# A change to a kernel

A Trainium2 kernel in raw Bass. Each change is traced through the code before it is run; then its result is given, and at the end why.

## The inputs

From the reference program:

~~~python
kernel_name = 'mk_flamingo_gated_d4_seqx_r8_c46f9c'
~~~

The reference program's inputs, by name, type and shape:

~~~text
x: float32 [8, 256, 128]
ctx_1024: float32 [8, 256, 128]
mask_BxS2_ik0: int32 [8, 256]
g_xattn: float32 [4]
g_ffn: float32 [4]
L0_xattn_Wq: float32 [128, 128]
L0_xattn_bq: float32 [128]
L0_xattn_Wk: float32 [128, 128]
L0_xattn_bk: float32 [128]
L0_xattn_Wv: float32 [128, 128]
L0_xattn_bv: float32 [128]
L0_xattn_Wo: float32 [128, 128]
L0_xattn_bo: float32 [128]
L0_ffn_base_w: float32 [128, 128]
L0_ffn_base_b: float32 [128]
L0_ffn_lora_A: float32 [8, 128, 16]
L0_ffn_lora_B: float32 [8, 16, 128]
L0_ffn_router_w: float32 [8, 128]
L0_ffn_router_b: float32 [8]
L1_xattn_Wq: float32 [128, 128]
L1_xattn_Wk: float32 [128, 128]
L1_xattn_Wv: float32 [128, 128]
L1_xattn_bv: float32 [128]
L1_xattn_Wo: float32 [128, 128]
L1_xattn_bo: float32 [128]
L1_ffn_router_w: float32 [64, 128]
L1_ffn_e_bias: float32 [64]
L1_ffn_Wg: float32 [64, 128, 64]
L1_ffn_Wu: float32 [64, 128, 64]
L1_ffn_Wd: float32 [64, 64, 128]
L1_ffn_SWg: float32 [128, 128]
L1_ffn_SWu: float32 [128, 128]
L1_ffn_SWd: float32 [128, 128]
L2_xattn_w_q: float32 [128, 128]
L2_xattn_w_k: float32 [128, 128]
L2_xattn_w_v: float32 [128, 128]
L2_xattn_w_o: float32 [128, 128]
L2_ffn_router_w: float32 [128, 14]
L2_ffn_w1: float32 [14, 128, 256]
L2_ffn_b1: float32 [14, 256]
L2_ffn_w2: float32 [14, 256, 128]
L2_ffn_b2: float32 [14, 128]
L3_xattn_Wq: float32 [128, 128]
L3_xattn_Wk: float32 [128, 128]
L3_xattn_Wv: float32 [128, 128]
L3_xattn_Wo: float32 [128, 128]
L3_xattn_bq: float32 [128]
L3_xattn_bk: float32 [128]
L3_xattn_bv: float32 [128]
L3_xattn_bo: float32 [128]
L3_ffn_q_w: float32 [128, 128]
L3_ffn_q_b: float32 [128]
L3_ffn_k_w: float32 [128, 64]
L3_ffn_k_b: float32 [64]
L3_ffn_v_w: float32 [128, 64]
L3_ffn_v_b: float32 [64]
L3_ffn_o_w: float32 [128, 128]
L3_ffn_o_b: float32 [128]
L3_ffn_router_w: float32 [128, 8]
L3_ffn_router_b: float32 [8]
L3_ffn_w1: float32 [8, 128, 256]
L3_ffn_b1: float32 [8, 256]
L3_ffn_w2: float32 [8, 256, 128]
L3_ffn_b2: float32 [8, 128]
~~~

## The kernel

This version passes the check below. Parts that the changes do not touch are left out, as marked.

~~~python
from contextlib import ExitStack
import concourse.bass as bass
from concourse import mybir
F32 = mybir.dt.float32
F16 = mybir.dt.float16
BF16 = mybir.dt.bfloat16
I32 = mybir.dt.int32
ACT = mybir.ActivationFunctionType
ALU = mybir.AluOpType
AX = mybir.AxisListType
P = 128
B, S, D = 8, 256, 128
T = B * S
NT = T // P
CH = 512
NC = T // CH
H, DH = 16, 8
EPS = 1e-5
BIG = float(2.0 ** 100)
# ... lines 20 to 26 left out
    dict(causal="incl", keymask=True, dk=8, dv=8, gate=0),
    dict(causal="strict", keymask=False, dk=8, dv=8, gate=1),
    dict(causal=None, keymask=True, dk=8, dv=8, gate=2),
    dict(causal="incl", keymask=False, dk=8, dv=8, gate=3),
    dict(causal=None, keymask=False, dk=4, dv=4, gate=None),
]
MOE = [
    dict(E=8, J=1, f=ACT.Identity),
    dict(E=64, J=32, f=ACT.Silu),
    dict(E=14, J=28, f=ACT.Gelu),
    dict(E=8, J=16, f=ACT.Gelu),
# ... lines 38 to 42 left out
W_OFF, n = {}, 0
for _l in range(5):
    for _k in "qkvo":
        W_OFF[_k, _l] = n
        n += D
for _k in ("base", "loraA", "loraB"):
    W_OFF[_k] = n
# ... lines 50 to 53 left out
W_N = n
C_OFF, n = {}, 0
for _l in range(5):
    for _k in "qk":
        C_OFF[_k, _l] = n
# ... lines 59 to 66 left out
C_N = C_OFF["zero"] + 4
R_OFF, n = {}, 0
for _l in range(5):
    for _k in "vo":
        R_OFF[_k, _l] = n
        n += D
for _k, _w in (("base", D), (("r", 0), 8), (("r", 3), 8), ("ebias", 64), ("g", 8)):
    R_OFF[_k] = n
    n += _w
R_N = n
# ... lines 77 to 82 stand in the diff
        def sb(name, shape, dt=F32):
            return ctx.enter_context(nc.sbuf_tensor(name, shape, dt))
        def sem(name):
            return ctx.enter_context(nc.semaphore(name))
        ps = ctx.enter_context(nc.psum_tensor("ps", [P, 8, CH], F32))
        x = sb("x", [P, NT * D])
        xn = sb("xn", [P, NT * D])
        xnT = sb("xnT", [P, T])
        ctxT = sb("ctxT", [P, T])
        ao = sb("ao", [P, T])
        xh = ao[:].bitcast(F16).rearrange("p (a t) -> p a t", a=2)
        wp = sb("wp", [P, W_N])
        wf = sb("wf", [P, WF])
        cols = sb("cols", [P, C_N])
        rows = sb("rows", [P, R_N])
        b2 = sb("b2", [28, 2, D])
        b2h = sb("b2h", [28, 2, 2, D], F16)
        ident = sb("ident", [P, P])
# ... lines 101 to 107 stand in the diff
        V = sb("V", [P, NT, H, VW])
        stats = sb("stats", [P, NT, 6])
        mom = sb("mom", [P, 6, NT])
        rstd = sb("rstd", [P, NT])
        neghalf = sb("neghalf", [P, NT])
        top = sb("top", [P, NT, 8])
        small = sb("small", [P, 4, NT, 8])
        coefT = sb("coefT", [P, T], F16)
        biasrow = coefT[0:H, :]
        Qs = sb("Qs", [P, 4, 4, S], F16)
        Ks = sb("Ks", [P, 4, 4, S], F16)
# ... lines 119 to 123 left out
        work = sb("work", [P, 5248])
# ... lines 125 to 133 left out
        hparts = work[:, 2048:4096].bitcast(F16).rearrange("p (r k c) -> p r k c", r=4, k=2)
        yT = work[:, 4096:4608]
        scrQ = nc.dram_tensor("scrQ", [4, 32, 4, T], F16, kind="Internal").ap()
        scrK = nc.dram_tensor("scrK", [4, 32, 4, T], F16, kind="Internal").ap()
        scrC = nc.dram_tensor("scrC", [64, T], F32, kind="Internal").ap()
        crows = xn[0:64, :].rearrange("p (c k) -> p c k", c=NC)
        cwide = Qs[:].rearrange("p b a t -> p (b a t)").bitcast(F32).rearrange("p (k c) -> p k c", k=4)
        wsem = [sem(f"experts_loaded{l}") for l in range(4)]
        s_coef = sem("coefs_written")
        crows_late = Ks[:].rearrange("p b a t -> p (b a t)").bitcast(F32)[0:64, :].rearrange("p (c k) -> p c k", c=NC)
# ... lines 144 to 149 stand in the diff
        for l in range(4):
# ... lines 151 to 156 stand in the diff
            else:
                expert_stage(nc, st, sem, l)
        with nc.Block() as block:
            @block.sync
            def _(sp):
                sp.dma_start(out.rearrange("b (t p) d -> p (b t) d", p=P),
                             x[:].rearrange("p (t d) -> p t d", d=D)).then_inc(s_out, 16)
                sp.wait_ge(s_out, 16)
class StageSemaphores:
    COUNT = 44
# ... lines 167 to 169 left out
        self.first = []
# ... lines 171 to 174 left out
    def next_stage(self):
        for s in self.open:
            self.nc.release_semaphore(s)
        last = range(self.first[self.turn], self.first[self.turn] + self.COUNT)
        self.open, self.used, self.turn = [], 0, 1 - self.turn
        return last
    def __call__(self, name):
        assert self.used < self.COUNT
        s = self.nc.alloc_semaphore(name=name, num=self.first[self.turn] + self.used)
# ... lines 184 to 186 left out
def bc(ap, shape):
    return ap.to_broadcast(shape)
def setup_stage(nc, st, dr, sem):
    ps, x, wp, cols, rows, b2 = (st[k] for k in ("ps", "x", "wp", "cols", "rows", "b2"))
    ao, ctxT, ident, work, xnT = st["ao"], st["ctxT"], st["ident"], st["work"], st["xnT"]
    maskrow, mask16 = work[0:1, 2048:4096].bitcast(I32), work[0:16, 4096:4224].bitcast(I32)
    keeprow = xnT[0:1, 0:1024].bitcast(BF16)
    ones = xnT[0:1, 1024:1088].bitcast(BF16)
    keep16 = xnT[0:16, 1088:1216]
    qrows, krows = st["sel"][0:32, 0:T], st["sel"][0:28, T:2 * T]
    s_in = sem("set_loaded")
    s_mask = sem("set_masks_loaded")
    s_keys = sem("set_key_masks_loaded")
    s_ctx, s_x = sem("set_ctx_loaded"), sem("set_x_loaded")
# ... lines 201 to 206 stand in the diff
        def _(sp):
            sp.dma_start(ao[:].rearrange("p (t d) -> p t d", d=D),
                         dr["ctx"].rearrange("b (t p) d -> p (b t) d", p=P)).then_inc(s_ctx, 16)
            sp.dma_start(ident[:], dr["ident"]).then_inc(s_ctx, 16)
            sp.dma_start(maskrow, dr["mask"].rearrange("b (o s) -> o (b s)", o=1)).then_inc(s_keys, 16)
# ... lines 212 to 217 stand in the diff
            sp.dma_start(b2[:], dr["b2"].rearrange("a e d -> e a d")).then_inc(s_in, 16)
            sp.wait_ge(s_qrows, 1)
            sp.wait_ge(s_krows, 1)
            for i in range(4):
                sp.dma_start(st["scrQ"][i, 24:32].rearrange("r a t -> (r a) t"), qrows).then_inc(st["s_const"], 16)
                sp.dma_start(st["scrK"][i, 25:32].rearrange("r a t -> (r a) t"), krows).then_inc(st["s_const"], 16)
        @block.tensor
        def _(pe):
            pe.wait_ge(s_ctx, 32)
            for c in range(NC):
                for k in range(4):
                    t = 4 * c + k
                    ins = pe.transpose(ps[:, c, k * P:(k + 1) * P], ao[:, t * D:(t + 1) * D], ident[:])
                ins.then_inc(s_t, 1)
            pe.wait_ge(s_kept, 2)
            for c in range(NC):
# ... lines 234 to 244 stand in the diff
            pool.wait_ge(s_var, 1)
            pool.tensor_tensor(st["rstd"][:], st["mom"][:, 5, :], st["neghalf"][:], ALU.pow)
        @block.scalar
        def _(act):
            for i in range(4):
                r = slice(32 * i, 32 * i + 32)
                for odd in range(2):
                    act.dma_start(st["maskf"][r, odd], dr["causal"].rearrange(
                        "(c r two) m k -> two r c m k", c=2, two=2)[odd]).then_inc(s_mask, 16)
                    act.dma_start(st["placef"][r, odd], dr["ident"].rearrange(
                        "(c r two) k -> two r c k", c=2, two=2)[odd]).then_inc(s_mask, 16)
            for c in range(NC):
                act.wait_ge(s_t, c + 1)
                act.copy(ctxT[:, c * CH:(c + 1) * CH], ps[:, c, :]).then_inc(s_copied, 1)
            for c in range(NC):
                act.wait_ge(s_spread, c + 1)
                act.copy(st["keep"][:, c * CH:(c + 1) * CH], ps[:, 4 + c, :])
            act.wait_ge(s_in, 64)
            act.activation(st["gate"][:], rows[:, R_OFF["g"]:R_OFF["g"] + 8], ACT.Tanh)
        @block.vector
        def _(dve):
# ... lines 266 to 268 left out
            dve.memset(st["sel"][0:4, 0:T], HALF).then_inc(s_qrows, 1)
# ... lines 270 to 279 left out
            dve.tensor_scalar(st["placef"][:, 1], st["placef"][:, 1], float(2.0 ** -40), None,
                              ALU.mult).then_inc(s_scaled, 1)
            dve.drain()
            for kind in range(3):
                dve.scalar_tensor_tensor(st["maskq"][:, :, kind, :], even[:, :, 2 - kind, :], 1.0 / BIG,
                                         odd[:, :, 2 - kind, :], ALU.mult, ALU.add)
            dve.wait_ge(s_x, 16)
            for c in range(NC):
                chunk_statistics(nc, st, dve, c)
# ... lines 289 to 294 stand in the diff
            dve.tensor_tensor(st["b2h"][:, 1], b2[:], st["b2h"][:, 0], ALU.subtract)
def chunk_statistics(nc, st, dve, c):
    for t in range(4 * c, 4 * c + 4):
        dve.bn_stats(st["stats"][:, t, :], st["x"][:, t * D:(t + 1) * D])
FIRST_TILES, LAST_TILES = slice(0, 12), slice(12, 16)
def variance(nc, st, dve, at, s_var):
    stats, mom = st["stats"], st["mom"]
# ... lines 302 to 310 left out
    dve.scalar_tensor_tensor(mom[:, 5, at], mom[:, 3, at], 0.25, mom[:, 2, at], ALU.mult, ALU.add).then_inc(s_var, 1)
def added_chunk(nc, st, dve, c, s_var):
    dve.drain()
    chunk_statistics(nc, st, dve, c)
    if c == NC - 2:
        variance(nc, st, dve, FIRST_TILES, s_var)
    if c == NC - 1:
        variance(nc, st, dve, LAST_TILES, s_var)
def inverse_deviation(st, pool, s_var):
    for n, at in enumerate((FIRST_TILES, LAST_TILES)):
        pool.wait_ge(s_var, n + 1)
        pool.tensor_tensor(st["rstd"][:, at], st["mom"][:, 5, at], st["neghalf"][:, at], ALU.pow)
def apply_norm(st, dve, c, s_xn):
    for t in range(4 * c, 4 * c + 4):
        tile = slice(t * D, (t + 1) * D)
        ins = dve.tensor_scalar(st["xn"][:, tile], st["x"][:, tile], st["mom"][:, 4, t:t + 1],
                                st["rstd"][:, t:t + 1], ALU.subtract, ALU.mult)
    ins.then_inc(s_xn, 1)
def turn_normed(st, pe, c, bank, s_xn, s_xt):
    pe.wait_ge(s_xn, c + 1)
    for k in range(4):
        t = 4 * c + k
        ins = pe.transpose(st["ps"][:, bank, k * P:(k + 1) * P], st["xn"][:, t * D:(t + 1) * D], st["ident"][:])
    ins.then_inc(s_xt, 1)
def copy_normed(st, act, c, bank, s_xt, s_xc):
    act.wait_ge(s_xt, c + 1)
    act.copy(st["xnT"][:, c * CH:(c + 1) * CH], st["ps"][:, bank, :]).then_inc(s_xc, 1)
# ... lines 338 to 341 left out
def load_experts(nc, st, sp, l, dr):
    for i, k in enumerate(("wg", "wu", "wd") if l == 1 else ("w1", "w2")):
        n = MOE[l]["cols"]
        sp.dma_start(st["wf"][:, i * n:(i + 1) * n], dr[f"L{l}_{k}"]).then_inc(st["wsem"][l], 16)
# ... lines 346 to 366 left out
PARTS = [("k", 0), ("k", 1), ("q", 0), ("k", 2), ("q", 1), ("k", 3), ("q", 2), ("q", 3)]
def attention_stage(nc, st, sem, a, dr):
    ended = sem.next_stage()
    own = a == 4
    att = ATT[a]
    causal, masked = att["causal"], att["keymask"]
    ps, wp, cols, rows, V, kf, parts, biasrow = (
        st[k] for k in ("ps", "wp", "cols", "rows", "V", "kf", "parts", "biasrow"))
    Qs, Ks, prob, ao, outT, rsum, xnT = (st[k] for k in ("Qs", "Ks", "prob", "ao", "outT", "rsum", "xnT"))
    maskq, place, bmax, mx, mxT, ident = (st[k] for k in ("maskq", "place", "bmax", "mx", "mxT", "ident"))
    x, wf, whi, keep = (st[k] for k in ("x", "wf", "whi", "keep"))
# ... lines 378 to 384 left out
    s_xn, s_xt, s_xc, s_var = (sem(f"p{a}_{k}") for k in ("xn", "xt", "xc", "var"))
    projected, high, low, low_masked, kept = (
        sem(f"p{a}_{k}") for k in ("projected", "high", "low", "low_masked", "kept"))
    written = [sem(f"p{a}_written{k}") for k in range(4)]
# ... lines 389 to 397 left out
    turned = sem(f"a{a}_turned")
    o_turned, o_copied, o_projected = (sem(f"o{a}_{k}") for k in ("turned", "copied", "projected"))
    layer, first_unit, cut, origin = SPLIT[a]
    wsem = st["wsem"][layer]
# ... lines 402 to 418 left out
    with nc.Block() as block:
        @block.tensor
        def _(pe):
            def project(p):
                kind, c = PARTS[p]
# ... lines 424 to 449 left out
            def row_piece(n, i, j):
                slot, at, r = where(n, i)
                bank = 2 * (ROWS_AT[n] % 2) + i
                M, q, k = ps[:, bank, :], Qs[r, slot, at, :], Ks[r, slot, at, :]
# ... lines 454 to 457 left out
                else:
                    c = j - 2
                    kind = maskq[r, c, 0:2, 64 * c:128] if causal == "strict" else \
# ... lines 461 to 465 left out
            def score_piece(m, i, j):
                slot, at, r = where(m, i)
                bank = 4 + (2 * m + i) % 3
                M, q, k = ps[:, bank, :], Qs[r, slot, at, :], Ks[r, slot, at, :]
# ... lines 470 to 615 left out
        def _(dve):
# ... lines 617 to 668 left out
            def add_output(c):
# ... lines 670 to 688 left out
                xc = x[:, c * CH:(c + 1) * CH]
                dve.scalar_tensor_tensor(xc, fresh, st["gate"][:, a:a + 1], xc, ALU.mult, ALU.add)
# ... lines 691 to 715 left out
        def _(pool):
            pool.sem_clear(ended)
            for p in range(len(PARTS)):
                if by_pool(p):
                    pool.wait_ge(high, p + 1)
                    pool.tensor_tensor(parts[:, p % 4, 1, :], kf[:, PARTS[p][1], :], parts[:, p % 4, 0, :],
                                       ALU.subtract).then_inc(low_masked, 1)
            wparts = wf[:].bitcast(F16).rearrange("p (c two) -> p two c", two=2)
            for u in range(NUNIT):
# ... lines 725 to 732 left out
                pool.tensor_scalar(to.rearrange("p a q i -> p a i q"),
                                   bm[:, :, 0:2].rearrange("p (a i) q -> p a i q", a=2), 1.0 / HALF, None,
                                   ALU.mult).then_inc(max_ready, 1)
                if u < first_unit:
                    continue
                if u == first_unit:
                    pool.wait_ge(wsem, 16 * MOE[layer]["mats"])
                at = slice(origin + cut * (u - first_unit),
                           min(origin + cut * (u - first_unit + 1), MOE[layer]["mats"] * MOE[layer]["cols"]))
                part = whi[:, 0:at.stop - at.start]
# ... lines 743 to 751 left out
        def _(sp):
            def write(p):
                kind, c = PARTS[p]
                scr, groups = {"k": (st["scrK"], (0, 2, 1)), "q": (st["scrQ"], (0, 1, 2))}[kind]
                tokens = slice(c * CH, (c + 1) * CH)
                for n, g in enumerate(groups):
# ... lines 758 to 761 left out
                    sp.dma_start(scr[:, 8 * g:8 * g + 8, :, tokens].rearrange("i d a t -> (d a) i t"),
                                 parts[:, p % 4, n // 2, :]).then_inc(written[p % 4], 16)
            def load(b):
                for kind in "kq":
                    p = PARTS.index((kind, b // 2))
                    sp.wait_ge(written[p % 4], 48 * (p // 4 + 1))
# ... lines 768 to 781 left out
            write(6)
            load(3)
            write(7)
            def maxima(u):
                sp.wait_ge(max_turned, u + 1)
                b, half = u // 2, u % 2
                rows_of = Qs[25:128:32, b % 4, 2 * half:2 * half + 2, :].rearrange("i a (c b r) -> i b (a c) r", c=2, b=4)
                for k in range(4):
# ... lines 790 to 797 stand in the diff
                    b = (n - 19) // 8 + 4
                    for i in range(2):
                        sp.wait_ge(scored[i], 8 * (b - 3))
                    load(b)
            maxima(NUNIT - 1)
            for k in range(2):
                sp.wait_ge(max_in[k], 64 * (NUNIT // 2))
def route_stage(nc, st, sem, l, dr):
    ended = sem.next_stage()
    ps, xnT, wp, rows, rt, top, small, coef = (
        st[k] for k in ("ps", "xnT", "wp", "rows", "rt", "top", "small", "coef"))
    E = MOE[l]["E"]
    own = l == 3
    s_xn, s_xt, s_xc = (sem(f"r{l}_{k}") for k in ("xn", "xt", "xc"))
    s_l, s_d, s_a, s_c, s_t = (sem(f"r{l}_{k}") for k in ("logits", "shifted", "exps", "coefs", "turned"))
    lg = ps[:, 0:2, :].rearrange("p b c -> p (b c)")[:, 0:NT * E].rearrange("p (t e) -> p t e", e=E)
    A, Bf, Cf, Df = (rt[:, i, :, 0:E] for i in range(4))
    xh = st["xh"]
    s_xh = sem(f"r{l}_x_first")
    s_copied = sem(f"r{l}_rows_copied")
    s_rows = sem(f"r{l}_rows_turned")
    crows = st["crows"] if l == 1 else st["crows_late"]
    def wide(v, e=E):
        return bc(v.rearrange("p (t o) -> p t o", o=1), [P, NT, e])
    with nc.Block() as block:
        @block.sync
        def _(sp):
            if l >= 1:
                for c in range(NC):
                    sp.wait_ge(s_copied, c + 1)
                    sp.dma_start(st["scrC"][0:E, c * CH:(c + 1) * CH], crows[0:E, c, :]).then_inc(st["s_coef"], 16)
        @block.tensor
        def _(pe):
            if not own:
                for c in range(NC):
                    turn_normed(st, pe, c, 4 + c, s_xn, s_xt)
            for t in range(NT):
                if not own and t % 4 == 0:
                    pe.wait_ge(s_xc, t // 4 + 1)
                ins = pe.matmul(lg[:, t, :], xnT[:, t * P:(t + 1) * P], wp[:, W_OFF["r", l]:W_OFF["r", l] + E],
                                start=True, stop=True)
            ins.then_inc(s_l, 1)
            pe.wait_ge(s_c, 1)
            if l >= 1:
                for t in range(NT):
                    ins = pe.transpose(ps[0:E, 4 + t // 4, t % 4 * P:(t % 4 + 1) * P], Bf[:, t, :], st["ident"][:])
                    if t % 4 == 3:
                        ins.then_inc(s_rows, 1)
            if l == 1:
                return
            turned = ps[:, 2:4, :].rearrange("p b c -> p (b c)").bitcast(F16)
            for t in range(NT):
                ins = pe.transpose(turned[0:2 * E, t * P:(t + 1) * P], coef[:, t, 0:2 * E], st["identh"][:])
            ins.then_inc(s_t, 1)
        @block.gpsimd
        def _(pool):
            pool.sem_clear(ended)
            if l > 0:
                for c in range(NC):
                    pool.wait_ge(s_xh, c + 1)
                    sl = slice(c * CH, (c + 1) * CH)
                    pool.tensor_tensor(xh[:, 1, sl], xnT[:, sl], xh[:, 0, sl], ALU.subtract)
        @block.scalar
        def _(act):
# ... lines 862 to 864 left out
            if l > 0:
                for c in range(NC):
                    if not own:
                        act.wait_ge(s_xc, c + 1)
# ... lines 869 to 882 left out
            turned = ps[:, 2:4, :].rearrange("p b c -> p (b c)").bitcast(F16)
            act.copy(st["coefT"][0:2 * E, :], turned[0:2 * E, :])
        @block.vector
        def _(dve):
# ... lines 887 to 937 left out
            else:
# ... lines 939 to 947 left out
                dve.tensor_tensor(Bf, A, wide(top[:, :, 0]), ALU.subtract).then_inc(s_d, 1)
# ... lines 949 to 962 left out
            if l != 2:
# ... lines 964 to 971 left out
                dve.tensor_scalar(s1, s1, scale, None, ALU.mult)
                dve.drain()
                dve.tensor_tensor(Bf, Bf, wide(s1), ALU.mult)
                dve.drain()
            if l == 1:
                dve.sem_inc(s_c, 1)
                return
# ... lines 979 to 984 stand in the diff
    E = MOE[0]["E"]
    up, acted, weighed, down = (sem(f"e0_{k}") for k in ("up", "copied", "weighed", "down"))
    s_var = sem("e0_var")
    GB, CB, YB = 0, 2, 4
    g = st["gate"][:, 4:5]
    base, down_w, up_w = (wp[:, W_OFF[k]:W_OFF[k] + D] for k in ("base", "loraB", "loraA"))
    with nc.Block() as block:
        @block.gpsimd
        def _(pool):
            pool.sem_clear(ended)
            inverse_deviation(st, pool, s_var)
        @block.tensor
        def _(pe):
# ... lines 998 to 1004 stand in the diff
                pe.matmul(ps[:, CB + c % 2, :], sel[0:2 * E, SEL_OFF[0]:SEL_OFF[0] + P], coefT[0:2 * E, chunk],
                          start=True, stop=True).then_inc(up, 1)
            do_up(0)
            for c in range(NC):
                if c + 1 < NC:
                    do_up(c + 1)
                for k in range(4):
# ... lines 1012 to 1017 left out
                ins.then_inc(down, 1)
        @block.scalar
        def _(act):
            for c in range(NC):
                if c >= 2:
                    act.wait_ge(weighed, c - 1)
                act.wait_ge(up, c + 1)
                act.copy(hid[:, c % 2, 0, :], ps[:, GB + c % 2, :]).then_inc(acted, 1)
        @block.vector
        def _(dve):
            x3 = x[:].rearrange("p (t d) -> p t d", d=D)
            bias = st["rows"][:, R_OFF["base"]:R_OFF["base"] + D].rearrange("p (o d) -> p o d", o=1)
            dve.scalar_tensor_tensor(x3, bc(bias, [P, NT, D]), g, x3, ALU.mult, ALU.add)
            def weigh(c):
                dve.wait_ge(acted, c + 1)
                if c >= 2:
                    dve.wait_ge(down, c - 1)
                dve.tensor_tensor(hid[:, c % 2, 1, :], hid[:, c % 2, 0, :], ps[:, CB + c % 2, :],
                                  ALU.mult).then_inc(weighed, 1)
            def add(c):
                dve.wait_ge(down, c + 1)
                xc = x[:, c * CH:(c + 1) * CH]
# ... lines 1040 to 1048 left out
def expert_stage(nc, st, sem, l):
    ended = sem.next_stage()
    ps, x, xn, xh, wf, cols, hid, hparts, yT, sel, coefT, b2h = (
        st[k] for k in ("ps", "x", "xn", "xh", "wf", "cols", "hid", "hparts", "yT", "sel", "coefT", "b2h"))
    m_ = MOE[l]
    E, f, N, per = m_["E"], m_["f"], m_["blocks"], 1 if l == 1 else 2
# ... lines 1055 to 1057 left out
    up, acted, weighed, first, second, down = (
        sem(f"e{l}_{k}") for k in ("up", "activated", "weighed", "first_part", "second_part", "down"))
    copied, turned, added, s_var = (sem(f"e{l}_{k}") for k in ("y_copied", "y_turned", "y_added", "var"))
    GB, UB, CB, YB = 0, 2, 4, 6
# ... lines 1062 to 1066 left out
    wparts = wf[:].bitcast(F16).rearrange("p (c two) -> p two c", two=2)
    PRODUCTS = ((0, 0), (0, 1), (1, 0))
# ... lines 1069 to 1074 left out
    def weight_parts(which, part, j):
        return wparts[:, part, bass.ds(j * P + which * N * P, P)]
    def steps(c, eng, body):
        for s in range(lead):
            body(s, s)
        with eng.Fori(0, (N - lead) // TURNS) as it:
            for k in range(TURNS):
                body(it * TURNS + (lead + k), lead + k)
    with nc.Block() as block:
        @block.sync
        def _(sp):
            sp.wait_ge(st["s_coef"], 16 * NC * l)
            if not gated:
                for q in range(NC * E):
                    if q >= 4:
                        sp.wait_ge(weighed, 2 * q - 4)
                    sp.dma_start(cwide[:, q % 4, :], scrC[q % E, q // E * CH:(q // E + 1) * CH].partition_broadcast(
                        P)).then_inc(coefs_in[q % 4], 16)
                return
            for c in range(NC):
                for j in range(N - 1):
                    if 32 * c + j >= 4:
                        sp.wait_ge(weighed, 2 + N * c + j - 2 if j >= 4 else 2 + N * c - 3 + j)
                    for half in range(2):
                        sp.dma_start(cwide[64 * half:64 * half + 64, j % 4, :],
                                     scrC[2 * j + half, c * CH:(c + 1) * CH].partition_broadcast(64)).then_inc(
                                         coefs_in[j % 4], 16)
        @block.gpsimd
        def _(pool):
            pool.sem_clear(ended)
            pool.sem_inc(second, 2)
            def split(c, s, r):
                m = N * c
                pool.wait_ge(first, s + (m + 1))
                pool.tensor_tensor(hparts[:, (m + r) % 4, 1, :], weighted(m + r),
                                   hparts[:, (m + r) % 4, 0, :], ALU.subtract).then_inc(second, 1)
            for c in range(NC):
                steps(c, pool, lambda s, r: split(c, s, r))
            if l < 3:
                inverse_deviation(st, pool, s_var)
        @block.tensor
        def _(pe):
            pe.sem_inc(down, 4)
# ... lines 1118 to 1122 left out
            def do_up(c, s, r):
                m = N * c
                pe.wait_ge(weighed, s + (m + 1))
                if gated:
                    product(ps[:, UB + (m + r) % 2, :], 1, s, c)
                ins = product(ps[:, GB + (m + r) % 2, :], 0, s, c)
                ins.then_inc(up, 1)
            def do_down(c, s, r, opens, closes):
                m = N * c
                pe.wait_ge(second, s + (m + 3))
                for i, (wpart, hpart) in enumerate(PRODUCTS):
                    ins = pe.matmul(ps[:, YB + c % 2, :], weight_parts(m_["mats"] - 1, wpart, s),
                                    hparts[:, (m + r) % 4, hpart, :], start=(opens and i == 0),
                                    stop=(closes and i == 2))
                ins.then_inc(down, 1)
            def turn(c):
                pe.wait_ge(copied, c + 1)
# ... lines 1140 to 1142 left out
                ins.then_inc(turned, 1)
# ... lines 1144 to 1165 left out
        def _(act):
            def activate(c, s, r):
# ... lines 1168 to 1170 left out
                bias = 0.0 if l < 2 else cols[:, bass.ds(s + C_OFF["b1", l], 1)]
                act.activation(act_out(m + r), ps[:, GB + (m + r) % 2, :], f,
                               bias=bias).then_inc(acted, 1)
# ... lines 1174 to 1178 left out
            def copy_output(c):
                if c > 0:
                    act.wait_ge(turned, c)
                act.wait_ge(down, N * (c + 1) + 4)
                act.copy(yT, ps[:, YB + c % 2, :]).then_inc(copied, 1)
# ... lines 1184 to 1194 left out
        def _(dve):
# ... lines 1196 to 1217 left out
            def add(c):
                dve.wait_ge(turned, c + 1)
                xc = x[:, c * CH:(c + 1) * CH]
# ... lines 1221 to 1229 left out
def kernel(**inputs):
# ... lines 1231 to 1236 left out
    def pad_heads(w):
        return np.concatenate([w.reshape(w.shape[0], H, 4), np.zeros((w.shape[0], H, 4), np.float32)],
                              axis=2).reshape(w.shape[0], H * DH)
# ... lines 1240 to 1244 left out
    bias = [{k: a[f"L0_xattn_b{k}"][None] for k in "qkvo"},
# ... lines 1246 to 1256 left out
    cols = []
# ... lines 1258 to 1271 left out
    sel = np.zeros((P, SEL_N), np.float16)
    for l in range(4):
        E = MOE[l]["E"]
# ... lines 1275 to 1283 left out
    causal = np.stack([np.where(m > 0, 0.0, -BIG).astype(np.float32) for m in (low, strict, strict0)], axis=1)
# ... lines 1285 to 1288 left out
    b2 = np.zeros((2, 28, D), np.float32)
# ... lines 1290 to 1304 left out
    dr = {k: nc.dram_tensor(f"in_{k}", v.shape, mybir.dt.from_np(v.dtype), kind="ExternalInput").ap()
          for k, v in arrays.items()}
# ... lines 1307 to 1310 left out
~~~

## The check

Each version is built for the chip and then run in the instruction-level simulator with its race detector on. The run must end, and the outputs must be finite and agree with the reference within bounds. A version can fail by a data race, a semaphore race, a deadlock, NaN or inf, wrong values, a read of memory that it has not written, or a refusal by the build. The simulator fills memory that was never written with NaN and refuses most reads of bytes that still belong to an earlier tile.

## Change 1, to the kernel above

~~~diff
--- before.py
+++ after.py
@@ -77,6 +77,9 @@
 SEL_OFF = {0: 0, 1: 128, 2: 128 + 32 * 128, 3: 128 + 32 * 128 + 14 * 128}
 SEL_N = 128 * (1 + 32 + 14 + 8)
 WF = 3 * 33 * 128
+TILES = NT + 13
+SLOTS = TILES * P
+GROUPS = (TILES + 3) // 4
 SPLIT = {0: (1, 7, 528, 0), 1: (1, 0, 495, 9 * 528), 2: (2, 5, 652, 0), 3: (3, 8, 256, 0), 4: (3, 0, 128, 8 * 256)}
 def build(nc, dr, out):
     with ExitStack() as ctx:
@@ -101,7 +104,12 @@
         identh = sb("identh", [P, P], F16)
         maskq = sb("maskq", [P, 2, 3, P], BF16)
         place = sb("place", [P, 2, P], BF16)
-        sel = sb("sel", [P, SEL_N], F16)
+        sel = sb("sel", [P, 2 * T], F16)
+        before = sb("before", [P, P], F16)
+        ones16 = sb("ones16", [P, P], F16)
+        count = sb("count", [P, 32])
+        tri = sb("tri", [P, 14, 14])
+        zeros = sb("zeros", [P, P])
         keep = sb("keep", [P, T], BF16)
         qkeep = sb("qkeep", [P, NT])
         gate = sb("gate", [P, 8])
@@ -144,6 +152,11 @@
         weighted_ring = Ks[:].rearrange("p b a t -> p (b a t)").bitcast(F32).rearrange("p (k c) -> p k c", k=4)
         s_out = sem("s_out")
         s_const = sem("fixed_rows_written")
+        s_zero = sem("slots_zeroed")
+        s_scattered = sem("rows_scattered")
+        s_gathered = [sem(f"rows_gathered{c}") for c in range(NC)]
+        scrX = nc.dram_tensor("scrX", [SLOTS, D], F32, kind="Internal").ap()
+        scrY = nc.dram_tensor("scrY", [SLOTS, D], F32, kind="Internal").ap()
         st = dict(locals())
         sem = StageSemaphores(nc)
         setup_stage(nc, st, dr, sem)
@@ -151,6 +164,9 @@
             attention_stage(nc, st, sem, l, dr)
             if l == 3:
                 attention_stage(nc, st, sem, 4, dr)
+            if l == 2:
+                sorted_stage(nc, st, sem, dr)
+                continue
             route_stage(nc, st, sem, l, dr)
             if l == 0:
                 adapter_stage(nc, st, sem)
@@ -201,6 +217,7 @@
     s_t, s_copied = sem("set_transposed"), sem("set_ctx_copied")
     s_scaled, s_var = sem("set_places_scaled"), sem("set_var")
     s_qrows, s_krows = sem("set_q_rows"), sem("set_k_rows")
+    s_strict, s_u = sem("set_strict_loaded"), sem("set_strict_turned")
     s_kept, s_spread, s_q = sem("set_keep_rows"), sem("set_keep_spread"), sem("set_q_mask_turned")
     with nc.Block() as block:
         @block.sync
@@ -212,6 +229,7 @@
             sp.dma_start(mask16, dr["mask"].rearrange("b (t p) -> (b t) p", p=P)).then_inc(s_keys, 16)
             sp.dma_start(x[:].rearrange("p (t d) -> p t d", d=D),
                          dr["x"].rearrange("b (t p) d -> p (b t) d", p=P)).then_inc(s_x, 16)
+            sp.dma_start(work[:, 4224:4352], dr["causal"][:, 1, :]).then_inc(s_strict, 16)
             sp.dma_start(wp[:], dr["wpack"]).then_inc(s_in, 16)
             sp.dma_start(cols[:], dr["cols"]).then_inc(s_in, 16)
             sp.dma_start(rows[:], dr["rows"].partition_broadcast(P)).then_inc(s_in, 16)
@@ -234,11 +252,22 @@
                 pe.matmul(ps[:, 4 + c, :], ones, keeprow[:, c * CH:(c + 1) * CH], start=True, stop=True).then_inc(s_spread, 1)
             pe.wait_ge(s_copied, 1)
             pe.transpose(ps[:, 0, 0:NT], keep16, ident[0:16, 0:16]).then_inc(s_q, 1)
+            pe.wait_ge(s_copied, 2)
+            pe.wait_ge(s_strict, 16)
+            pe.transpose(ps[:, 1, 0:P], work[:, 4224:4352], ident[:]).then_inc(s_u, 1)
         @block.gpsimd
         def _(pool):
             pool.memset(krows, -HALF).then_inc(s_krows, 1)
             pool.memset(st["mx"][:], 0.0)
             pool.memset(st["V"][:], 1.0)
+            pool.memset(st["zeros"][:], 0.0)
+            pool.memset(st["ones16"][:], 1.0)
+            pool.memset(st["tri"][:], 0.0)
+            for j in range(TILES):
+                pool.memset(st["count"][:, j:j + 1], float(j))
+            pool.drain()
+            for e in range(14):
+                pool.memset(st["tri"][:, e, 0:e + 1], 1.0)
             pool.wait_ge(s_mask, 256)
             pool.wait_ge(s_scaled, 1)
             pool.tensor_tensor(st["place"][:], st["placef"][:, 0], st["placef"][:, 1], ALU.add)
@@ -289,6 +318,8 @@
             variance(nc, st, dve, slice(0, NT), s_var)
             dve.wait_ge(s_q, 1)
             dve.tensor_copy(st["qkeep"][:], ps[:, 0, 0:NT])
+            dve.wait_ge(s_u, 1)
+            dve.tensor_scalar(st["before"][:], ps[:, 1, 0:P], 0.0, None, ALU.is_equal)
             dve.wait_ge(s_in, 64)
             dve.tensor_copy(st["b2h"][:, 0], b2[:])
             dve.drain()
@@ -790,8 +821,10 @@
                     sp.dma_start(rows_of[:, k], mxT[32 * k:32 * k + 4, u % 2]).then_inc(max_in[u % 2], 16)
             for n in range(NPAIR + 2):
                 if a == 0 and n == 56:
-                    for first, last in ((0, SEL_OFF[1]), (SEL_OFF[2], SEL_N)):
-                        sp.dma_start(st["sel"][:, first:last], dr["sel"][:, first:last]).then_inc(st["wsem"][0], 16)
+                    sp.dma_start(st["sel"][:, 0:P], dr["sel"][:, 0:P]).then_inc(st["wsem"][0], 16)
+                    sp.dma_start(st["scrX"].rearrange("(j p) d -> p j d", p=P),
+                                 st["zeros"][:].rearrange("p (o d) -> p o d", o=1).to_broadcast([P, TILES, D])).then_inc(
+                                     st["s_zero"], 16)
                 if n >= 6 and n % 4 == 2:
                     maxima((n - 6) // 4)
                 if n >= 19 and n % 8 == 3 and (n - 19) // 8 + 4 < B:
@@ -979,6 +1012,267 @@
             dve.tensor_copy(coef[:, :, 0:E], Bf)
             dve.drain()
             dve.tensor_tensor(coef[:, :, E:2 * E], Bf, coef[:, :, 0:E], ALU.subtract).then_inc(s_c, 1)
+def sorted_stage(nc, st, sem, dr):
+    ended = sem.next_stage()
+    l, E, N = 2, 14, 28
+    ps, x, xn, xnT, wp, cols, work, top, small = (
+        st[k] for k in ("ps", "x", "xn", "xnT", "wp", "cols", "work", "top", "small"))
+    sel, Qs, Ks, scrX, scrY = (st[k] for k in ("sel", "Qs", "Ks", "scrX", "scrY"))
+    s_xn, s_xt, s_xc, s_var = (sem(f"m_{k}") for k in ("xn", "xt", "xc", "var"))
+    logits, picked, ranked, placed, numbered = (
+        sem(f"m_{k}") for k in ("logits", "picked", "ranked", "placed", "numbered"))
+    shifted, exps, b2_in, b2_split = (sem(f"m_{k}") for k in ("shifted", "exps", "b2_loaded", "b2_split"))
+    scattered, gathered = st["s_scattered"], st["s_gathered"]
+    written = [sem(f"m_written{k}") for k in range(2)]
+    sorted_in = [sem(f"m_sorted_in{g}") for g in range(GROUPS)]
+    turned, first, second = (sem(f"m_{k}") for k in ("sorted_turned", "sorted_first", "sorted_second"))
+    up, acted, split, down, copied = (sem(f"m_{k}") for k in ("up", "activated", "hidden_split", "down", "y_copied"))
+    def part(at, n):
+        return work[:, at:at + n]
+    A, Bx, Dm, t1 = (part(at, NT * E).rearrange("p (t e) -> p t e", e=E) for at in (0, 256, 512, 768))
+    cmp = part(1024, E * 16).rearrange("p (e k) -> p e k", k=16)
+    trit = part(1280, E * E).rearrange("p (e k) -> p e k", k=E)
+    cmp2 = work[0:1, 1536:1536 + TILES * E].rearrange("p (j e) -> p j e", e=E)
+    h32 = part(2048, 768).rearrange("p (r c) -> p r c", r=3)
+    hparts = part(2816, 768).bitcast(F16).rearrange("p (r k c) -> p r k c", r=3, k=2)
+    M = part(3584, 112).bitcast(F16).rearrange("p (t e) -> p t e", e=E)
+    share, tiles, ends, start = (part(at, E) for at in (3712, 3728, 3744, 3760))
+    posf, total, coefg = (part(at, NT) for at in (3776, 3824, 3808))
+    pos = part(3792, NT).bitcast(mybir.dt.uint32)
+    owner = work[0:1, 3904:3904 + TILES]
+    at256 = work[0:1, 3840:3840 + TILES].bitcast(I32)
+    at2 = work[0:1, 3872:3872 + TILES].bitcast(I32)
+    ys = part(4096, 1024).rearrange("p (k c) -> p k c", k=2)
+    only = small[:, 3, :, :]
+    xhi, xlo = (q[:].rearrange("p b a t -> p (b a t)") for q in (Qs, Ks))
+    b2row = Ks[:].rearrange("p b a t -> p (b a t)").bitcast(F32)[0:1, 0:E * D]
+    b2w = sel[0:1, 0:2 * E * D].rearrange("p (e k d) -> p e k d", e=E, k=2)
+    b2flat = sel[0:1, 0:2 * E * D]
+    lg = ps[:, 0, 0:NT * E].rearrange("p (t e) -> p t e", e=E)
+    rank = ps[:, 1, 0:(NT + 1) * E].rearrange("p (t e) -> p t e", e=E)
+    wparts = st["wf"][:].bitcast(F16).rearrange("p (c two) -> p two c", two=2)
+    PRODUCTS = ((0, 0), (0, 1), (1, 0))
+    LAGT = 2
+    HB, YB = 2, 5
+    g = st["gate"][:, 4 + l:5 + l]
+    def in_group(gr):
+        return min(4, TILES - 4 * gr)
+    def sorted32(gr):
+        at = (xnT if gr < 4 else st["ao"])[:, gr % 4 * CH:gr % 4 * CH + in_group(gr) * D]
+        return at
+    def wide(v, e):
+        return bc(v.rearrange("p (t o) -> p t o", o=1), [P, v.shape[1], e])
+    with nc.Block() as block:
+        @block.tensor
+        def _(pe):
+            for c in range(NC):
+                turn_normed(st, pe, c, 4 + c, s_xn, s_xt)
+            for t in range(NT):
+                if t % 4 == 0:
+                    pe.wait_ge(s_xc, t // 4 + 1)
+                ins = pe.matmul(lg[:, t, :], xnT[:, t * P:(t + 1) * P], wp[:, W_OFF["r", l]:W_OFF["r", l] + E],
+                                start=True, stop=True)
+            ins.then_inc(logits, 1)
+            pe.wait_ge(picked, 1)
+            pe.matmul(rank[:, 0:NT, :], st["before"][:], M, start=True, stop=False)
+            pe.matmul(rank[:, NT, :], st["ones16"][:], M[:, 0, :], start=False, stop=False)
+            for t in range(NT):
+                last = NT if t == 0 else NT + 1
+                ins = pe.matmul(rank[:, t + 1:last, :], st["ones16"][:],
+                                bc(M[:, t:t + 1, :], [P, last - t - 1, E]), start=False, stop=(t == NT - 1))
+            ins.then_inc(ranked, 1)
+            pe.wait_ge(numbered, 1)
+            expert = [pe.value_load(at256[:, j:j + 1], min_val=0, max_val=13 * 256) for j in range(TILES)]
+            def turn_sorted(gr):
+                pe.wait_ge(sorted_in[gr], 16)
+                if gr == 0:
+                    pe.wait_ge(placed, 1)
+                if gr >= 2:
+                    pe.wait_ge(second, gr - 1)
+                at = sorted32(gr)
+                for k in range(in_group(gr)):
+                    ins = pe.transpose(ps[:, gr % 2, k * P:(k + 1) * P], at[:, k * P:(k + 1) * P], st["ident"][:])
+                ins.then_inc(turned, 1)
+            def do_up(j):
+                if j % 4 == 0:
+                    pe.wait_ge(second, j // 4 + 1)
+                if j >= 3:
+                    pe.wait_ge(acted, 2 * (j - 2))
+                for b in range(2):
+                    for i, (wpart, xpart) in enumerate(PRODUCTS):
+                        ins = pe.matmul(ps[:, HB + j % 3, b * P:(b + 1) * P],
+                                        wparts[:, wpart, bass.ds(expert[j] + b * P, P)],
+                                        (xhi, xlo)[xpart][:, j * P:(j + 1) * P], start=(i == 0), stop=(i == 2))
+                ins.then_inc(up, 1)
+            def do_down(j):
+                if j == 0:
+                    pe.wait_ge(b2_split, 1)
+                pe.wait_ge(split, j + 1)
+                if j % 4 == 0 and j >= 8:
+                    pe.wait_ge(copied, j // 4 - 1)
+                y = ps[:, YB + j // 4 % 2, j % 4 * P:(j % 4 + 1) * P]
+                for k in range(2):
+                    pe.matmul(y, st["ones16"][0:1, :], b2flat[:, bass.ds(expert[j] + k * D, D)], start=(k == 0),
+                              stop=False)
+                for b in range(2):
+                    for i, (wpart, hpart) in enumerate(PRODUCTS):
+                        ins = pe.matmul(y, hparts[:, j % 3, hpart, b * P:(b + 1) * P],
+                                        wparts[:, wpart, bass.ds(expert[j] + (N * P + b * P), P)], start=False,
+                                        stop=(b == 1 and i == 2))
+                ins.then_inc(down, 1)
+            turn_sorted(0)
+            for j in range(TILES + LAGT):
+                if j % 4 == 1 and j // 4 + 1 < GROUPS:
+                    turn_sorted(j // 4 + 1)
+                if j < TILES:
+                    do_up(j)
+                if j >= LAGT:
+                    do_down(j - LAGT)
+        @block.scalar
+        def _(act):
+            for c in range(NC):
+                copy_normed(st, act, c, 4 + c, s_xt, s_xc)
+            act.wait_ge(shifted, 1)
+            act.activation(Bx, Bx, ACT.Exp).then_inc(exps, 1)
+            act.wait_ge(numbered, 1)
+            bias_at = [act.value_load(at2[:, j:j + 1], min_val=0, max_val=26) for j in range(TILES)]
+            def first_parts(gr):
+                act.wait_ge(turned, gr + 1)
+                n = in_group(gr) * P
+                act.copy(xhi[:, gr * CH:gr * CH + n], ps[:, gr % 2, 0:n]).then_inc(first, 1)
+            def copy_output(gr):
+                act.wait_ge(down, min(4 * gr + 4, TILES))
+                if gr >= 2:
+                    act.wait_ge(written[gr % 2], 16 * (gr // 2))
+                n = in_group(gr) * P
+                act.copy(ys[:, gr % 2, 0:n], ps[:, YB + gr % 2, 0:n]).then_inc(copied, 1)
+            first_parts(0)
+            for j in range(TILES):
+                if j % 4 == 1 and j // 4 + 1 < GROUPS:
+                    first_parts(j // 4 + 1)
+                act.wait_ge(up, j + 1)
+                if j >= 3:
+                    act.wait_ge(split, j - 2)
+                for b in range(2):
+                    act.activation(h32[:, j % 3, b * P:(b + 1) * P], ps[:, HB + j % 3, b * P:(b + 1) * P], ACT.Gelu,
+                                   bias=cols[:, bass.ds(bias_at[j] + (C_OFF["b1", 2] + b), 1)]).then_inc(acted, 1)
+                if j % 4 == 3 and j >= 7:
+                    copy_output(j // 4 - 1)
+            copy_output(GROUPS - 2)
+            copy_output(GROUPS - 1)
+        @block.vector
+        def _(dve):
+            for c in range(NC):
+                apply_norm(st, dve, c, s_xn)
+            dve.memset(only, BIG)
+            dve.wait_ge(logits, 1)
+            dve.tensor_copy(A, lg)
+            dve.drain()
+            for t in range(NT):
+                dve.max(top[:, t, :], A[:, t, :])
+            dve.drain()
+            dve.tensor_copy(only[:, :, 0], top[:, :, 0])
+            dve.tensor_tensor(Bx, A, wide(top[:, :, 0], E), ALU.subtract).then_inc(shifted, 1)
+            dve.drain()
+            for t in range(NT):
+                dve.match_replace(Dm[:, t, :], only[:, t, :], A[:, t, :], -BIG)
+            dve.drain()
+            dve.tensor_scalar(M, Dm, -BIG / 2, None, ALU.is_le).then_inc(picked, 1)
+            dve.wait_ge(ranked, 1)
+            dve.tensor_scalar(share, rank[:, NT, :], 1.0 / P, None, ALU.mult)
+            dve.drain()
+            dve.tensor_tensor(cmp, bc(share.rearrange("p (e o) -> p e o", o=1), [P, E, 16]),
+                              bc(st["count"][:, 0:16].rearrange("p (o k) -> p o k", o=1), [P, E, 16]), ALU.is_gt)
+            dve.drain()
+            dve.tensor_reduce(tiles, cmp, AX.X, ALU.add)
+            dve.drain()
+            dve.tensor_tensor(trit, st["tri"][:], bc(tiles.rearrange("p (o k) -> p o k", o=1), [P, E, E]), ALU.mult)
+            dve.drain()
+            dve.tensor_reduce(ends, trit, AX.X, ALU.add)
+            dve.drain()
+            dve.tensor_tensor(start, ends, tiles, ALU.subtract)
+            dve.drain()
+            dve.tensor_scalar(start, start, float(P), None, ALU.mult)
+            dve.drain()
+            dve.tensor_tensor(t1, rank[:, 0:NT, :], bc(start.rearrange("p (o e) -> p o e", o=1), [P, NT, E]), ALU.add)
+            dve.drain()
+            dve.tensor_tensor(t1, t1, M, ALU.mult)
+            dve.drain()
+            dve.tensor_reduce(posf, t1, AX.X, ALU.add)
+            dve.drain()
+            dve.tensor_copy(pos, posf).then_inc(placed, 1)
+            dve.tensor_tensor(cmp2, bc(ends[0:1].rearrange("p (o e) -> p o e", o=1), [1, TILES, E]),
+                              bc(st["count"][0:1, 0:TILES].rearrange("p (j o) -> p j o", o=1), [1, TILES, E]), ALU.is_le)
+            dve.drain()
+            dve.tensor_reduce(owner, cmp2, AX.X, ALU.add)
+            dve.drain()
+            dve.tensor_scalar(owner, owner, 13.0, None, ALU.min)
+            dve.drain()
+            dve.tensor_scalar(at256, owner, 256.0, None, ALU.mult)
+            dve.tensor_scalar(at2, owner, 2.0, None, ALU.mult).then_inc(numbered, 1)
+            dve.wait_ge(exps, 1)
+            dve.tensor_reduce(total, Bx, AX.X, ALU.add)
+            dve.drain()
+            dve.reciprocal(coefg, total)
+            dve.drain()
+            dve.tensor_scalar(coefg, coefg, g, None, ALU.mult)
+            def second_parts(gr):
+                dve.wait_ge(first, gr + 1)
+                n = in_group(gr) * P
+                dve.tensor_tensor(xlo[:, gr * CH:gr * CH + n], ps[:, gr % 2, 0:n], xhi[:, gr * CH:gr * CH + n],
+                                  ALU.subtract).then_inc(second, 1)
+            dve.wait_ge(b2_split, 1)
+            second_parts(0)
+            for j in range(TILES):
+                if j % 4 == 1 and j // 4 + 1 < GROUPS:
+                    second_parts(j // 4 + 1)
+                dve.wait_ge(acted, 2 * j + 2)
+                if j >= 3:
+                    dve.wait_ge(down, j - 2)
+                dve.tensor_copy(hparts[:, j % 3, 0, :], h32[:, j % 3, :])
+                dve.drain()
+                dve.tensor_tensor(hparts[:, j % 3, 1, :], h32[:, j % 3, :], hparts[:, j % 3, 0, :],
+                                  ALU.subtract).then_inc(split, 1)
+            for c in range(NC):
+                dve.wait_ge(gathered[c], 64)
+                for t in range(4 * c, 4 * c + 4):
+                    tile = slice(t * D, (t + 1) * D)
+                    dve.scalar_tensor_tensor(x[:, tile], xn[:, tile], coefg[:, t:t + 1], x[:, tile], ALU.mult, ALU.add)
+                added_chunk(nc, st, dve, c, s_var)
+        @block.gpsimd
+        def _(pool):
+            pool.sem_clear(ended)
+            pool.wait_ge(b2_in, 16)
+            row = b2row.rearrange("p (e d) -> p e d", e=E)
+            pool.tensor_copy(b2w[:, :, 0, :], row)
+            pool.drain()
+            pool.tensor_tensor(b2w[:, :, 1, :], row, b2w[:, :, 0, :], ALU.subtract).then_inc(b2_split, 1)
+            pool.wait_ge(st["s_zero"], 16)
+            pool.wait_ge(placed, 1)
+            for t in range(NT):
+                pool.indirect_dma_start(scrX, bass.IndirectOffsetOnAxis(ap=pos[:, t:t + 1], axis=0),
+                                        xn[:, t * D:(t + 1) * D], None).then_inc(scattered, 16)
+            for k in range(2):
+                pool.wait_ge(written[k], 16 * ((GROUPS + 1 - k) // 2))
+            for t in range(NT):
+                pool.indirect_dma_start(xn[:, t * D:(t + 1) * D], None, scrY,
+                                        bass.IndirectOffsetOnAxis(ap=pos[:, t:t + 1], axis=0)).then_inc(gathered[t // 4], 16)
+            inverse_deviation(st, pool, s_var)
+        @block.sync
+        def _(sp):
+            sp.dma_start(b2row.rearrange("p (e d) -> p e d", e=E),
+                         dr["b2"][0:1, 0:E, :]).then_inc(b2_in, 16)
+            sp.wait_ge(scattered, 16 * NT)
+            for gr in range(GROUPS):
+                n = in_group(gr)
+                sp.dma_start(sorted32(gr).rearrange("p (k d) -> p k d", d=D),
+                             scrX[4 * gr * P:(4 * gr + n) * P, :].rearrange("(k p) d -> p k d", p=P)).then_inc(
+                                 sorted_in[gr], 16)
+            for gr in range(GROUPS):
+                n = in_group(gr)
+                sp.wait_ge(copied, gr + 1)
+                sp.dma_start(scrY[4 * gr * P:(4 * gr + n) * P, :].rearrange("(k p) d -> p k d", p=P),
+                             ys[:, gr % 2, 0:n * P].rearrange("p (k d) -> p k d", d=D)).then_inc(written[gr % 2], 16)
 def adapter_stage(nc, st, sem):
     ended = sem.next_stage()
     ps, x, xnT, wp, hid, sel, coefT = (st[k] for k in ("ps", "x", "xnT", "wp", "hid", "sel", "coefT"))
@@ -998,7 +1292,7 @@
             def do_up(c):
                 chunk = slice(c * CH, (c + 1) * CH)
                 if c == 0:
-                    pe.wait_ge(st["wsem"][0], 32)
+                    pe.wait_ge(st["wsem"][0], 16)
                 if c >= 2:
                     pe.wait_ge(weighed, c - 1)
                 pe.matmul(ps[:, GB + c % 2, :], up_w, xnT[:, chunk], start=True, stop=True)
~~~

### Trace

1. Hunks in order.
- Constants: TILES = 29, SLOTS = 3712, GROUPS = 8.
- Buffers: `sel` shrinks to 4096 fp16; `before`, `ones16`, `count`, `tri`, `zeros` are added.
- Build: semaphores `s_zero`, `s_scattered`, `s_gathered[4]` and DRAM `scrX`, `scrY` are added.
- Layer loop: for l == 2, `sorted_stage` and `continue` replace `route_stage` and `expert_stage`.
- Setup: the strict mask is loaded to work[4224:4352], transposed into bank 1 and compared into `before`; Pool adds memsets.
- Attention 0, n == 56: a shorter `sel` load and the zeroing of scrX.
- The new `sorted_stage`: banks 0-7, `work`, Qs, Ks, xnT, ao, xn.
- Adapter: the wait on wsem[0] drops from 32 to 16.

2. SBUF space. `sel` goes from 7040 × 2 = 14080 bytes to 8192, saving 5888. The additions are 256 + 256 + 128 + 784 + 512 = 1936 bytes. The total falls. `qrows` and `krows` end at column 2T = 4096, exactly the new width. In the sorted stage, b2flat needs 2 × 14 × 128 = 3584 columns, which fits.

3. Setup. Does the transpose into bank 1 meet the context copy? `pe.wait_ge(s_copied, 2)` follows ACT's read of bank 1, and the spread matmuls use banks 4-7. DVE waits on `s_u` before reading. The source has 0 for k < m and -BIG elsewhere; after the transpose, `is_equal` 0.0 gives 1 where the row index precedes the column index. Region 4224:4352 starts after mask16, which ends at 4224. The placement of maskf and placef is in left-out lines. Pool's `tri` zeros are drained before the ones are written.

4. wsem[0]. One DMA now adds 16 and the adapter waits for 16. scrX is zeroed under `s_zero`, which Pool waits on before it scatters. The adapter reads sel[0:16, 0:128], which the retained load supplies. Whether `expert_stage` 3 still reads `sel` is in left-out lines; its printed coefficients come through scrC and `cwide`.

5. Work regions in the sorted stage. h32 is 2048:2816, hparts 2816:3584, M 3584:3696, share 3712, tiles 3728, ends 3744, start 3760, posf 3776:3792, pos to 3808, coefg to 3824, total to 3840, at256 3840:3869, at2 3872:3901, owner 3904:3933, ys 4096:5120. cmp ends at 1248, trit at 1476, cmp2 at 1942. None overlap.

6. Do the rank matmuls accumulate properly in bank 1? The first has `start=True` on columns 0:224. The Trainium skill's PSUM page says this clears the bits of the whole bank, so the start=False write to rank[:, 16] overwrites. For t = 0, columns 1:16 receive M[0], and rank[16] already took it separately. For t = 1, columns 2:17; for t = 15, column 16 alone. The sums are correct. At most 16 + 13 = 29 tiles can be needed, so positions stay below 3712.

7. Sorted-stage ring counts.
- turn_sorted(0) waits for `placed`, after DVE's reads of lg and rank. turn_sorted(2) waits second ≥ 1, which frees bank 0.
- do_up(3) waits acted ≥ 2, freeing bank 2; do_up(28) waits acted ≥ 52, tile 25's count.
- do_down(8) waits copied ≥ 1, freeing bank 5. ACT calls copy_output(0) at j = 7, needing down ≥ 4, which PE reaches at its own j = 5.
- ACT at j = 27 calls copy_output(5); groups 6 and 7 follow the loop. The last needs down ≥ 29, reached by PE's iteration 30.
- hparts slot reuse waits `down`, and h32 reuse waits `split`. No cycle appears.

8. DMA traffic. The scatter reads xn after `placed`. `scattered` must reach its full 16 × 16 = 256 before the sorted loads. Those overwrite xnT and ao after the router's reads. written[0] and written[1] each reach 64, with four groups apiece, and Pool waits for exactly 64 on both before gathering. Each gathered[c] receives four DMAs, 64, and is consumed at 64. b2row occupies Ks until Pool has split it; DVE waits `b2_split` before writing xlo. The local handshakes are complete.

9. Semaphores. The new stage takes about 31 of its 44 numbers. Its Pool clears the preceding stage's range, so skipping two stages leaves the alternation intact.

10. What did the removed layer-2 stages supply? `route_stage` with l ≥ 1 does, four times, `sp.dma_start(st["scrC"]...).then_inc(st["s_coef"], 16)`, so each routed layer contributes 64. `s_coef` is built outside StageSemaphores and is cumulative. Its consumer is the first instruction on SP in `expert_stage`: `sp.wait_ge(st["s_coef"], 16 * NC * l)`.

11. Before the change:
- l = 1: value 64, wait 64.
- l = 2: value 128, wait 128.
- l = 3: value 192, wait 192.

After it:
- l = 1: value 64, wait 64.
- l = 2: `continue` skips route_stage. sorted_stage has no increment of `s_coef`; it neither unpacks nor names it.
- l = 3: route_stage raises the value to 128, and the wait is for 192.

Could another printed line close the gap? Setup, attention, adapter and the sorted stage show no `s_coef` increment, and the diff touches neither the wait nor the increment.

12. Consequence. At l = 3, SP never passes the wait and issues no broadcast into `cwide`. `coefs_in` stays at zero, so the weighting, the later `weighed` waits and the end of the block starve. The final output block is never reached.

13. Weighing. The sorted stage's own handshakes close in this trace, and no build refusal is visible. The number of live value_load registers (29 on PE and on ACT) is a smaller risk on which the Trainium skill does not say. The missing 64 on `s_coef` is certain on every schedule. The forecast is a hang in the last expert stage, with SP waiting for 192 while the semaphore stands at 128.

Verdict before the run: it deadlocks (chance of passing: 4 in 100).

### Result

The version deadlocked.

~~~text
DeadlockException: Deadlock detected!
simulate(): machine quiescent with 51 timeline(s) still parked — deadlock:
  core 0 I-20244: parked on SemWait { wait: SyncWait { sync_type: semaphore, id: 104, ant_name: Some("coefs_written"), wait_mode: sem_ge_imm, wait_value: Some(192), wait_reg: None }, receive_overhead_ns: 0 }
  core 0 I-20309: parked on SemWait { wait: SyncWait { sync_type: semaphore, id: 116, ant_name: Some("e3_first_part"), wait_mode: sem_ge_imm, wait_value: Some(1), wait_reg: None }, receive_overhead_ns: 35 }
  core 0 I-20476: parked on SemWait { wait: SyncWait { sync_type: semaphore, id: 115, ant_name: Some("e3_weighed"), wait_mode: sem_ge_imm, wait_value: Some(3), wait_reg: None }, receive_overhead_ns: 29 }
[cut]
~~~

## Trying a fix

Steps 10 and 11 found it. `coefs_written` is `s_coef`, parked at 192, which is `16 * NC * l` for l = 3. Only layers 1 and 3 still raise it, 64 each, so 128 is its last value. The `e3_weighed` and `e3_first_part` waits starve behind it.

~~~diff
--- before.py
+++ after.py
@@ -1378,5 +1378,5 @@
         @block.sync
         def _(sp):
-            sp.wait_ge(st["s_coef"], 16 * NC * l)
+            sp.wait_ge(st["s_coef"], 16 * NC * (1 if l == 1 else 2))
             if not gated:
                 for q in range(NC * E):
~~~

`expert_stage` now runs for l = 1 and l = 3 only, and the waits become 64 and 128. Both are the full counts of all writes issued so far, so no coefficient row is read early. No buffer or semaphore is added. The risk is a fault hidden behind the hang: wrong values from the sorted stage, or a left-out line of layer 3 that relied on `sel` or on the old layer 2. The printed handshakes and regions look sound, so passing is likelier. Chance of passing: 80 in 100.

The patched version passed the check.

The pass confirms that 128 is reachable at layer 3 and that no further fault stops this version in the check; the patched version was not run on a chip. It cures the fault, since the wait still covers every `scrC` write, and it gives up no overlap and no part of the change. No second place to mend is printed. That the `e3_` waits starve behind SP rests on left-out vector lines and is likely.

## Why change 1 failed

The code gives the rule: a wait above the sum of all increments never ends. Before the change, layer 2's `route_stage` supplied its own four increments, so the layers up to l that raise `s_coef` (layer 0 does not) numbered exactly l and the product with l was right. The Trainium skill on debugging hangs lists unsatisfiable semaphore waits as a cause of hangs, so a chip would hang too; not run.

The trace in hindsight. Steps 10 and 11 decide the case and hold. Recounts agree: 31 stage semaphores, 1936 added bytes against 5888 saved, acted ≥ 52 at `do_up(28)`, 64 on each `written`. Step 12's chain through `coefs_in` rests on left-out vector lines, though the parked waits fit it. Step 3 left the placement of maskf and placef open, and step 4 left open whether layer 3 reads `sel`; the pass shows no fault from either. The patched version keeps the sorted stage and its `value_load` calls unchanged, which settles the register doubt of step 13 for the build and the simulator.

To carry over. When one layer's stage is replaced in a kernel with a semaphore that counts across layers, sum the increments that remain and compare them with every later wait whose value is computed from the layer number.
